# A change to a kernel

A Trainium2 kernel in raw Bass. Each change is traced through the code before it is run; then its result is given, and at the end why.

## The inputs

The reference program's inputs, by name, type and shape:

~~~text
x: float32 [8, 256, 256]
ctx_1024: float32 [8, 256, 256]
L0_xattn_Wq: float32 [256, 256]
L0_xattn_bq: float32 [256]
L0_xattn_Wk: float32 [256, 256]
L0_xattn_bk: float32 [256]
L0_xattn_Wv: float32 [256, 256]
L0_xattn_bv: float32 [256]
L0_xattn_Wo: float32 [256, 256]
L0_xattn_bo: float32 [256]
L0_ffn_router_w1: float32 [256, 128]
L0_ffn_router_w2: float32 [128, 16]
L0_ffn_w1: float32 [16, 256, 512]
L0_ffn_w2: float32 [16, 256, 512]
L0_ffn_w3: float32 [16, 512, 256]
L1_xattn_Wq: float32 [1024, 256]
L1_xattn_bq: float32 [1024]
L1_xattn_Wk: float32 [1024, 256]
L1_xattn_bk: float32 [1024]
L1_xattn_Wv: float32 [1024, 256]
L1_xattn_bv: float32 [1024]
L1_xattn_Wo: float32 [256, 1024]
L1_ffn_router_w: float32 [8, 256]
L1_ffn_w1: float32 [256, 3072]
L1_ffn_w2: float32 [3072, 256]
L2_ffn_ln_gamma: float32 [256]
L2_ffn_ln_beta: float32 [256]
L2_ffn_fc1_q: int32 [256, 1024]
L2_ffn_fc1_scales: float32 [2, 1024]
L2_ffn_fc1_bias: float32 [1024]
L2_ffn_fc2_q: int32 [1024, 256]
L2_ffn_fc2_scales: float32 [8, 256]
L2_ffn_fc2_bias: float32 [256]
L3_xattn_in_proj_weight: float32 [768, 256]
L3_xattn_in_proj_bias: float32 [768]
L3_xattn_out_proj_weight: float32 [256, 256]
L3_xattn_out_proj_bias: float32 [256]
L3_ffn_weight: float32 [256, 256]
L3_ffn_bias: float32 [256]
~~~

## The kernel

This version passes the check below. Parts that the changes do not touch are left out, as marked.

~~~python
from contextlib import ExitStack
import concourse.bass as bass
from concourse import mybir
P = 128
F32 = mybir.dt.float32
F32R = mybir.dt.float32r
I32 = mybir.dt.int32
U32 = mybir.dt.uint32
ALU = mybir.AluOpType
ACT = mybir.ActivationFunctionType
AX = mybir.AxisListType
B, S, D = 8, 256, 256
TILES = B * S // P
KC = D // P
TB = S // P
EPS = 1e-5
BANK = 512
def first(n):
    return isinstance(n, int) and n == 0
# ... lines 20 to 24 left out
def norm_stats(nc, dve, src, sem, buf, tile0, n, count, at=0):
    for j in range(n):
        last = nc.vector.bn_stats(buf.stats[:, at + j, :], src[:, tile0 + j, :])
    last.then_inc(sem["stats"], 1)
    dve.wait_ge(sem["stats"], count + 1)
    nc.vector.memset(buf.veps[:, at:at + n], EPS)
    for j in range(n):
        last = nc.vector.bn_aggr(buf.mv[:, at + j, :], buf.stats[:, at + j, :])
    last.then_inc(sem["aggr"], 1)
    dve.wait_ge(sem["aggr"], count + 1)
    nc.vector.tensor_tensor(buf.veps[:, at:at + n], buf.veps[:, at:at + n], buf.mv[:, at:at + n, 1], ALU.add).then_inc(sem["veps"], 1)
def norm_rstd(nc, pool, chip, sem, buf, n, count, at=0):
    pool.wait_ge(sem["veps"], count + 1)
    nc.gpsimd.tensor_tensor(buf.rstd[:, at:at + n], buf.veps[:, at:at + n], chip.minus_half[:, 0:n], ALU.pow).then_inc(sem["rstd"], 1)
def norm_apply(nc, dve, src, sem, buf, tile0, n, count, out, sem_out, at=0):
    dve.wait_ge(sem["rstd"], count + 1)
    for j in range(n):
        last = nc.vector.tensor_scalar(out[:, j, :], src[:, tile0 + j, :], buf.mv[:, at + j, 0:1], buf.rstd[:, at + j:at + j + 1],
                                       ALU.subtract, ALU.mult)
    last.then_inc(sem_out, 1)
def early_norms(nc):
    at = -(-nc.sbuf_base // 32) * 32
# ... lines 47 to 70 left out
    norm_apply(nc, dve, chip.x, sem, chip.early, g * GT, GT, g, chip.early.hn[:, g * GT:(g + 1) * GT, :], sem["hn"], g * GT)
def stage_semaphores(nc, chip, stage, names):
    sems = {name: nc.alloc_semaphore(name=f"{stage}_{name}") for name in names.split()}
    chip.sems.this_stage += sems.values()
    return sems
# ... lines 76 to 85 left out
def norm_buffers(nc, ctx, stage, n):
    buf = Bufs()
    buf.stats = ctx.enter_context(nc.sbuf_tensor(f"{stage}_stats", [P, n, 6], F32))
    buf.mv = ctx.enter_context(nc.sbuf_tensor(f"{stage}_mv", [P, n, 2], F32))
    buf.veps = ctx.enter_context(nc.sbuf_tensor(f"{stage}_veps", [P, n], F32))
    buf.rstd = ctx.enter_context(nc.sbuf_tensor(f"{stage}_rstd", [P, n], F32))
    return buf
def head_attention(nc, chip, stage, w, prefetch):
    H, HD = 16, 64
    SCALE = HD ** -0.5
    E = H * HD
    NCH = E // P
# ... lines 98 to 100 left out
    NPROB = 4
    NPB = 2
    LAG = 3
    CPR = BANK // S
    NKQ = NCH // CPR
    NV = TB * E // BANK
# ... lines 107 to 114 stand in the diff
    PER = [len(rounds[k::NPB]) for k in range(NPB)]
    def unit(u):
        c, qt = divmod(u, TB)
        return c, (2 * c, 2 * c + 1), qt
    def rows(h):
        return (slice(0, HD), slice(HD, P)) if h % 2 == 0 else (slice(HD, P), slice(0, HD))
# ... lines 121 to 127 stand in the diff
    with ExitStack() as ctx:
        def sb(name, shape, dt=F32):
            return ctx.enter_context(nc.sbuf_tensor(f"{stage}_{name}", shape, dt))
        def pb(name, shape):
            return ctx.enter_context(nc.psum_tensor(f"{stage}_{name}", shape, F32))
        nb = norm_buffers(nc, ctx, stage, TB)
        hn = sb("hn", [P, TB, D])
        hT_hi, hT_lo = sb("hT_hi", [P, KC, S], F32R), sb("hT_lo", [P, KC, S], F32R)
        ctxT = sb("ctxT", [P, KC, S])
        ctx_hi, ctx_lo = sb("ctx_hi", [P, KC, S], F32R), sb("ctx_lo", [P, KC, S], F32R)
        fresh = {what: [sb(f"{what}_fresh_{n}", [P, CPR, S], F32R) for n in ("hi", "lo")] for what in "kq"}
        k_hi = sb("k_hi", [P, H, S], F32R)
        k_lo = sb("k_lo", [P, H, S], F32R)
        q2 = sb("q2", [P, H, S], F32R)
        vb = sb("vb", [P, TB, E])
        prob = sb("prob", [P, NPROB, 2, S])
        probT = sb("probT", [P, 2, KC, 2, S])
        oT_hi = sb("oT_hi", [P, NCH, TB, P], F32R)
        oT_lo_late = sb("oT_lo", [P, NCH - w.oT_early, TB, P], F32R)
        nmax = sb("nmax", [P, NPROB, 2])
        rsum = sb("rsum", [P, NPROB, 2])
        rinv = sb("rinv", [P, NPROB, 2])
        ps_score = [pb(f"score{i}", [P, 2, S]) for i in range(NB)]
        ps_T = [pb(f"T{i}", [P, KC, 2, P]) for i in range(2)]
        ps_o = [pb(f"o{i}", [P, S]) for i in range(2)]
        ps_p = [pb(f"proj{i}", [P, BANK]) for i in range(NPB)]
        sem = stage_semaphores(nc, chip, stage,
                   "stats aggr veps rstd hn zeros proj0 proj1 out ctx ctx_hi ctx_lo hT_hi hT_lo k_hi k_lo "
                   "q_hi q_lo vb score nmax prob rinv probn T probT pv oT oT_lo Wo_hi Wo_lo xadd wload x x_rest "
                   "k_placed0 k_placed1 k_placed2 k_placed3 q_placed0 q_placed1 q_placed2 q_placed3 e_stats e_aggr e_veps e_rstd e_hn")
# ... lines 158 to 165 stand in the diff
        def consumed(f, name):
            if name == "hT":
                return sem["hT_lo"], f + 1
            what, i = name
            if what == "v":
                return sem["vb"], f * NV + i + 1
            return sem[what + "_lo"], f * NCH + (i + 1) * CPR
# ... lines 173 to 176 left out
        def _(sp):
            def context(f):
                if not first(f):
                    sp.wait_ge(sem["ctx_lo"], f)
                for kc in range(KC):
                    sp.dma_start(ctxT[:, kc, :], chip.ctxT_dram[kc * P:(kc + 1) * P, bass.ds(f * S, S)]).then_inc(sem["ctx"], 16)
            context(0)
            for s in range(chip.x_early, GROUPS):
# ... lines 185 to 198 stand in the diff
                    for name, f in rounds_at(s, b, more, delay=1):
                        if name != "hT" and name[0] != "v":
                            place(f, *name)
                    if s == LAG + 2 and part is not None:
# ... lines 203 to 211 stand in the diff
                places(b, True, b - 1 if b - 1 < prefetch.early_parts else None)
            n += prefetch.early_parts
            places(B - 1, False)
            sp.wait_ge(sem["vb"], B * NV)
            n += prefetch.behind(sp, sem["wload"])
            sp.wait_ge(sem["wload"], 16 * n)
# ... lines 218 to 228 stand in the diff
                return ps_p[r % NPB]
            def front(f, name):
                if name == "hT":
                    pe.wait_ge(sem["hn"], f + 1)
                else:
                    if name == ("k", 0):
                        pe.wait_ge(sem["ctx_lo"], f + 1)
                    if name == ("q", 0):
                        pe.wait_ge(sem["hT_lo"], f + 1)
                    W, W_hi, W_lo = weights[name[0]]
                ps = claim(f, name)
# ... lines 240 to 244 left out
                elif name[0] == "v":
                    half, j = divmod(name[1], TB)
# ... lines 247 to 250 left out
                else:
                    hi, lo = (ctx_hi, ctx_lo) if name[0] == "k" else (hT_hi, hT_lo)
# ... lines 253 to 259 left out
            def scores(b, u):
# ... lines 261 to 264 left out
                after(pe, sem["prob"], b * NU + u + 1 - NB)
# ... lines 266 to 269 left out
                last.then_inc(sem["score"], 1)
            def transposes(b, u):
                pe.wait_ge(sem["probn"], b * NU + u + 1)
                after(pe, sem["probT"], b * NU + u - 1)
# ... lines 274 to 276 left out
                last.then_inc(sem["T"], 1)
            def weighted_values(b, c):
                if c % (NCH // 2) == 0:
                    pe.wait_ge(sem["vb"], b * NV + (1 if c == 0 else 2) * TB)
                pe.wait_ge(sem["probT"], b * NU + TB * (c + 1))
# ... lines 282 to 294 left out
                after(pe, sem["xadd"], b)
# ... lines 296 to 302 left out
            def batch(b, more):
                for s in range(NU):
                    scores(b, s)
                    if s >= LAG:
                        transposes(b, s - LAG)
                    elif not first(b):
                        transposes(b - 1, NU + s - LAG)
                    if s == OUT_STEP and not first(b):
# ... lines 311 to 313 left out
                    elif s <= LAG and (NU + s - LAG) % TB == 0 and not first(b):
                        weighted_values(b - 1, (NU + s - LAG) // TB - 1)
                    for name, f in rounds_at(s, b, more):
# ... lines 317 to 323 stand in the diff
            batch(B - 1, False)
            for u in range(NU - LAG, NU + 1):
                if u < NU:
# ... lines 327 to 331 left out
        def _(dve):
            def context_low(f):
                dve.wait_ge(sem["ctx_hi"], f + 1)
# ... lines 335 to 354 stand in the diff
                elif name[0] == "v":
                    place_v(f, name[1])
                else:
                    for c in range(name[1] * CPR, (name[1] + 1) * CPR):
                        low_part(name[0], f, c)
            def largest(b, u):
                dve.wait_ge(sem["score"], b * NU + u + 1)
                nc.vector.tensor_reduce(nmax[:, u % NPROB, :], ps_score[u % NB][:, :, :], AX.X, ALU.max, negate=True).then_inc(sem["nmax"], 1)
            def normalise(b, u):
                dve.wait_ge(sem["prob"], b * NU + u + 1)
                nc.vector.reciprocal(rinv[:, u % NPROB, :], rsum[:, u % NPROB, :]).then_inc(sem["rinv"], 1)
                dve.wait_ge(sem["rinv"], b * NU + u + 1)
                for i in range(2):
                    last = nc.vector.tensor_scalar(prob[:, u % NPROB, i, :], prob[:, u % NPROB, i, :], rinv[:, u % NPROB, i:i + 1], None, ALU.mult)
# ... lines 369 to 373 left out
            def add(b):
                dve.wait_ge(sem["out"], b + 1)
                xt = chip.x[:, bass.ds(b * TB, TB), :]
                nc.vector.tensor_tensor(xt, xt, ps_p[OUT][:, :].rearrange("p (j d) -> p j d", j=TB), ALU.add).then_inc(sem["xadd"], 1)
# ... lines 378 to 386 left out
                            dve.wait_ge(sem["vb"], B * NV)
                        early_stats(nc, dve, chip, e_sem, g)
            def batch(b, more):
                for s in range(NU):
# ... lines 391 to 401 left out
                    if more and s == 0:
                        if first(b):
                            for back in chip.x_back[1:]:
                                dve.wait_ge(back, 16)
                        norm_stats(nc, dve, chip.x, sem, nb, (b + 1) * TB, TB, b + 1)
                    if more and s == 2:
                        norm_apply(nc, dve, chip.x, sem, nb, (b + 1) * TB, TB, b + 1, hn, sem["hn"])
                    if s == OUT_STEP + 1 and not first(b):
                        add(b - 1)
                    if not more:
                        norms_ahead(s)
                    if more and s == CTX_STEP:
# ... lines 414 to 421 stand in the diff
            with dve.Fori(1, B - 1) as b:
                batch(b, True)
            batch(B - 1, False)
# ... lines 425 to 430 left out
        def _(act):
            def context_high(f):
                act.wait_ge(sem["ctx"], 16 * KC * (f + 1))
                if not first(f):
                    act.wait_ge(*projected(f - 1, ("v", NV - 1)))
# ... lines 436 to 452 stand in the diff
                elif name[0] in "kq":
                    for c in range(name[1] * CPR, (name[1] + 1) * CPR):
                        high_part(name[0], f, c)
            def exponentials(b, u):
                act.wait_ge(sem["nmax"], b * NU + u + 1)
                for i in range(2):
                    last = nc.scalar.activation(prob[:, u % NPROB, i, :], ps_score[u % NB][:, i, :], ACT.Exp,
                                                bias=nmax[:, u % NPROB, i:i + 1], accum_out=rsum[:, u % NPROB, i:i + 1])
                last.then_inc(sem["prob"], 1)
            def keep_probT(b, u):
                c, hh, qt = unit(u)
                act.wait_ge(sem["T"], b * NU + u + 1)
                if qt == 0:
                    after(act, sem["pv"], b * NCH + c - 1)
                nc.scalar.copy(probT[:, c % 2, :, :, qt * P:(qt + 1) * P], ps_T[u % 2][:, :, :, :]).then_inc(sem["probT"], 1)
            def keep_output(b, c):
                act.wait_ge(sem["pv"], b * NCH + c + 1)
                nc.scalar.activation(oT_hi[:, c, :, :], ps_o[c % 2][:, :].rearrange("p (q s) -> p q s", q=TB), ACT.Identity,
                                     bias=w.bv[:, c:c + 1]).then_inc(sem["oT"], 1)
            def batch(b, more):
                for s in range(NU):
                    for name, f in rounds_at(s, b, more, delay=1):
                        read_round(f, name)
                    if s >= LAG:
                        keep_probT(b, s - LAG)
                    elif not first(b):
                        keep_probT(b - 1, NU + s - LAG)
                    exponentials(b, s)
                    if s > LAG and (s - LAG) % TB == 0:
                        keep_output(b, (s - LAG) // TB - 1)
                    elif s <= LAG and (NU + s - LAG) % TB == 0 and not first(b):
# ... lines 484 to 497 stand in the diff
            batch(B - 1, False)
            for u in range(NU - LAG, NU + 1):
                if u < NU:
                    keep_probT(B - 1, u)
                if u % TB == 0:
                    keep_output(B - 1, u // TB - 1)
        @block.gpsimd
# ... lines 505 to 512 stand in the diff
                norm_rstd(nc, pool, chip, sem, nb, TB, f)
            for g in range(chip.early_groups):
                early_rstd(nc, pool, chip, e_sem, g)
def narrow_head_attention(nc, chip, stage, w, prefetch, late=(), x_rest=(), linear=None, out=None, start=()):
    H, HD = 16, 16
    SCALE = HD ** -0.5
    E = H * HD
    NCH = E // P
    NPAIR = H // 2
    NT = B * NPAIR
    PPU = 4
# ... lines 524 to 529 left out
    NPT = 4
    NO = 4
    NV = 3
    NPROJ = 3
    LAG = 7
    HALF = 64
    K1, K2 = 3 * HD, 3 * HD + 2
    STRIP = 2 * HD
# ... lines 538 to 545 left out
    BLOCK, TOP, TINY = 32, 7.5, 1e-30
# ... lines 547 to 569 left out
    with ExitStack() as ctx:
        def sb(name, shape, dt=F32):
            return ctx.enter_context(nc.sbuf_tensor(f"{stage}_{name}", shape, dt))
        def pb(name, shape):
            return ctx.enter_context(nc.psum_tensor(f"{stage}_{name}", shape, F32))
        nb = norm_buffers(nc, ctx, stage, TB)
        hn = sb("hn", [P, TB, D])
        hT_hi, hT_lo = sb("hT_hi", [P, KC, S], F32R), sb("hT_lo", [P, KC, S], F32R)
        ctxT = sb("ctxT", [P, KC, S])
# ... lines 579 to 581 left out
        k_hi, k_lo, q_hi, q_lo = (sb(n, [P, NCH, S], F32R) for n in ("k_hi", "k_lo", "q_hi", "q_lo"))
        qa, ka = (sb(n, [P, RING, PPU, S], F32R) for n in ("qa", "ka"))
        vb = sb("vb", [P, NV, TB, H, STRIP])
        row_of_ones = sb("row_of_ones", [K2 - K1, S], F32R)
        probT = sb("probT", [P, NPT, 2, KC, S])
# ... lines 587 to 589 left out
        nmax = sb("nmax", [P, 2, TB, 2 * PPU])
        m_hi, m_lo = (sb(n, [2 * PPU, 2, S], F32R) for n in ("m_hi", "m_lo"))
        rinv = sb("rinv", [P, 2, 2 * TB * PPU])
# ... lines 593 to 600 left out
        sem = stage_semaphores(nc, chip, stage,
                               "stats aggr veps rstd hn ones bq W_hi W_lo ctx ctx_hi ctx_lo xbias wload late x_next x_rest "
                               "row_of_ones ka_ones x_first ident k_raw q_raw v_raw consts hTp qp kp vp mTp OTp BTp outp hT_hi hT_lo q_hi q_lo k_hi k_lo vb m_hi m_lo rinv on oT xadd "
                               "score nmax st exp pv osb qrow0 qrow1 qrow2 qrow3 krow0 krow1 krow2 krow3 mrow0 mrow1"
                               + (" e_stats e_aggr e_veps e_rstd e_hn" if start else "")
                               + (" l_stats l_aggr l_veps l_rstd l_hn amax qscale iscale v grid unit low big t_ up upp step rows_ "
# ... lines 607 to 610 left out
        consumed = {"hT": "hT_lo", "q": "q_lo", "k": "k_lo", "v": "vb", "mT": "m_lo", "OT": "on", "BT": "oT", "out": "xadd", "XT": "kept", "lin": "l_xadd"}
        ROWS = 2 * 3 * 16
        def placed(kind, u):
            return sem[f"{kind}row{u % RING}"], ROWS * (u // RING + 1)
        def three(a_hi, a_lo, b_hi, b_lo):
            return [(a, b, kc) for a, b in ((a_hi, b_hi), (a_hi, b_lo), (a_lo, b_hi)) for kc in range(KC)]
        def bank(kind, n):
            return ps_proj[BANK_OF[kind, n]]
        block = ctx.enter_context(nc.Block())
        @block.sync
        def _(sp):
# ... lines 622 to 625 left out
            def place(kind, u, parts=(0, 1, 2)):
                f, c = divmod(u, UPB)
                hi, lo, to = (q_hi, q_lo, qa) if kind == "q" else (k_hi, k_lo, ka)
                sp.wait_ge(sem[kind + "_lo"], f + 1)
                for t, part in enumerate((hi, lo, hi) if kind == "q" else (hi, hi, lo)):
                    for i in range(2 if t in parts else 0):
                        row = i * HALF + t * HD
                        sp.dma_start(to[row:row + HD, u % RING, :, :].bitcast(F32),
                                     part[i * HALF:(i + 1) * HALF, c, :].bitcast(F32)).then_inc(placed(kind, u)[0], 16)
# ... lines 635 to 672 left out
                    pe.wait_ge(sem["hn"], n + 1)
# ... lines 674 to 681 left out
                        pe.wait_ge(sem["hT_lo"], n + 1)
# ... lines 683 to 693 left out
                    pe.wait_ge(sem["nmax"], 2 * PPU * (n + 1))
# ... lines 695 to 733 left out
                        pe.wait_ge(sem["nmax"], 2 * (T - 1) + i + 1)
# ... lines 735 to 752 left out
                    last_s.then_inc(sem["score"], 1)
# ... lines 754 to 758 left out
                    pe.wait_ge(sem["vb"], f + 1)
# ... lines 760 to 785 left out
                dve.wait_ge(sem["hT_hi"], f + 1)
                nc.vector.tensor_tensor(hT_lo[:, :, :], bank("hT", f)[:, :].rearrange("p (k s) -> p k s", k=KC),
                                        hT_hi[:, :, :].bitcast(F32), ALU.subtract).then_inc(sem["hT_lo"], 1)
            def low_part(kind, f):
                lo, hi, bias = (k_lo, k_hi, w.bk) if kind == "k" else (q_lo, q_hi, w.bq)
                dve.wait_ge(sem[kind + "_hi"], f + 1)
# ... lines 792 to 806 left out
                nc.vector.reciprocal(rinv[:, u % 2, :], heads[:, :, HD]).then_inc(sem["rinv"], 1)
                after(dve, sem["BTp"], u - 1)
                dve.wait_ge(sem["rinv"], u + 1)
                nc.vector.tensor_tensor(on[:, u % 2, :, :].rearrange("p q (h d) -> p (q h) d", d=HD), heads[:, :, 0:HD],
                                        rinv[:, u % 2, :].unsqueeze(2).to_broadcast([P, 2 * TB * PPU, HD]), ALU.mult).then_inc(sem["on"], 1)
            def largest(t, i):
                u, j = divmod(t, PPU)
                if i == 0 and j == 0:
                    after(dve, sem["mTp"], u - 1)
                dve.wait_ge(sem["score"], 2 * t + i + 1)
                nc.vector.tensor_reduce(nmax[:, u % 2, :, i * PPU + j], ps_s[i][:, :, :], AX.X, ALU.max, negate=True).then_inc(sem["nmax"], 1)
            def add(b):
                if w.bo is not None:
                    dve.wait_ge(sem["xbias"], b + 1)
                dve.wait_ge(sem["outp"], b + 1)
                xt = chip.x[:, b * TB:(b + 1) * TB, :]
                nc.vector.tensor_tensor(xt, xt, bank("out", b)[:, :].rearrange("p (j d) -> p j d", j=TB), ALU.add).then_inc(sem["xadd"], 1)
# ... lines 824 to 845 left out
                    dve.wait_ge(sem["xadd"], i)
# ... lines 847 to 852 left out
                        dve.wait_ge(sem["wload"], 32)
# ... lines 854 to 911 left out
                        after(dve, sem["hTp"], f)
                        norm_apply(nc, dve, chip.x, sem, nb, f * TB, TB, f, hn, sem["hn"])
# ... lines 914 to 942 left out
                act.wait_ge(sem["hTp"], f + 1)
                after(act, sem["qp"], f)
                nc.scalar.copy(hT_hi[:, :, :], bank("hT", f)[:, :].rearrange("p (k s) -> p k s", k=KC)).then_inc(sem["hT_hi"], 1)
# ... lines 946 to 955 left out
                last.then_inc(sem[kind + "_hi"], 1)
# ... lines 957 to 1009 left out
            def place_first_queries():
                act.wait_ge(sem["q_hi"], 1)
                for t in (0, 2):
                    for i in range(2):
                        row = i * HALF + t * HD
                        act.dma_start(qa[row:row + HD, 0, :, :].bitcast(F32),
                                      q_hi[i * HALF:(i + 1) * HALF, 0, :].bitcast(F32)).then_inc(placed("q", 0)[0], 16)
# ... lines 1017 to 1049 left out
                    loads = prefetch(act, sem["wload"])
            act.wait_ge(sem["wload"], 16 * loads)
# ... lines 1052 to 1063 left out
                    pool.wait_ge(sem["hn"], b + 1)
# ... lines 1065 to 1067 left out
            def context_low(f):
                pool.wait_ge(sem["ctx_hi"], f + 1)
                nc.gpsimd.tensor_tensor(ctx_lo[:, :, :], ctxT[:, :, :], ctx_hi[:, :, :].bitcast(F32), ALU.subtract).then_inc(sem["ctx_lo"], 1)
# ... lines 1071 to 1113 left out
def expert_choice_ffn(nc, chip, stage, w, prefetch, heads):
# ... lines 1115 to 1122 left out
    with ExitStack() as ctx:
# ... lines 1124 to 1127 left out
        sb("early", [P, chip.early.words])
        nb, hn = chip.early, chip.early.hn
        E_G = chip.early_groups
        hT = sb("hT", [P, KC, B * S])
        routerT = sb("routerT", [P, B * S])
        prob = sb("prob", [P, S])
        nmax = sb("nmax", [P, 1])
        rsum = sb("rsum", [P, 1])
        rinv = sb("rinv", [P, 1])
        best = sb("best", [P, CAP])
        place = sb("place", [P, CAP], U32)
# ... lines 1139 to 1145 left out
        rows = hn[:, 0:2 * SLOTS, :].rearrange("p (q s) d -> p q s d", q=2)
        z = hn[:, 2 * SLOTS:4 * SLOTS, :].rearrange("p (q s) d -> p q s d", q=2)
        rowsT_hi, rowsT_lo = (sb(f"rowsT_{n}", [P, KC, SN], F32R) for n in ("hi", "lo"))
# ... lines 1149 to 1159 left out
        sem = stage_semaphores(nc, chip, stage,
                   "stats aggr veps rstd hn hTp hT hidden routerT logit top next nmax exp slotp slot "
                   "saved heads_hi heads_lo rows_due gathered0 gathered1 rowsTp rowsT up gate y y_hi y_lo rowsT_lo W_hi W_lo down weighted added wload raw")
# ... lines 1163 to 1173 left out
                    sp.wait_ge(sem["hn"], g - E_G + 1)
# ... lines 1175 to 1178 left out
                sp.dma_start(w.raw, chip.experts_dram[bass.ds(e * P, P), :]).then_inc(sem["raw"], 16)
# ... lines 1180 to 1190 left out
            def transpose_h(g):
                if g >= E_G:
                    pe.wait_ge(sem["hn"], g - E_G + 1)
                for kc in range(KC):
                    after(pe, sem["hT"], (g - 1) * KC + kc + 1)
                    for j in range(GT):
                        last = nc.tensor.transpose(ps_T[kc][:, j * P:(j + 1) * P], hn[:, g * GT + j, kc * P:(kc + 1) * P], chip.ident[:, :])
                    last.then_inc(sem["hTp"], 1)
# ... lines 1199 to 1375 left out
        def _(act):
            def keep_hT(g):
                for kc in range(KC):
                    act.wait_ge(sem["hTp"], g * KC + kc + 1)
                    nc.scalar.copy(hT[:, kc, g * GN:(g + 1) * GN], ps_T[kc][:, :]).then_inc(sem["hT"], 1)
# ... lines 1381 to 1478 left out
def context_attention(nc, chip, stage, prefetch, w, q):
    with ExitStack() as ctx:
        def sb(name, shape, dt=F32):
            return ctx.enter_context(nc.sbuf_tensor(f"{stage}_{name}", shape, dt))
        def pb(name, shape):
            return ctx.enter_context(nc.psum_tensor(f"{stage}_{name}", shape, F32))
        nb = norm_buffers(nc, ctx, stage, TB)
        hn = sb("hn", [P, TB, D])
        hT = sb("hT", [P, KC, S])
        ctxT = sb("ctxT", [P, KC, B * S])
        ctxr = sb("ctxr", [P, TILES, D])
        prob = sb("prob", [P, TB, S])
        probT = sb("probT", [P, KC, TB, P])
        nmax = sb("nmax", [P, TB])
        rsum = sb("rsum", [P, TB])
        rinv = sb("rinv", [P, TB])
        ps_h = pb("h", [P, KC, S])
# ... lines 1496 to 1502 stand in the diff
            def context(f):
                after(sp, sem["ctxT"], 16 * KC * f)
                after(sp, sem["ctxr"], 16 * f)
                for kc in range(KC):
                    sp.dma_start(ctxT[:, kc, bass.ds(f * S, S)], chip.ctxT_dram[kc * P:(kc + 1) * P, bass.ds(f * S, S)]).then_inc(sem["ctxT"], 16)
                sp.dma_start(ctxr[:, bass.ds(f * TB, TB), :], chip.ctx_dram[bass.ds(f * S, S), :].rearrange("(t p) d -> p t d", p=P)).then_inc(sem["ctxr"], 16)
# ... lines 1509 to 1511 left out
            for f in range(B):
                context(f)
                if f == B - 4:
                    raw = prefetch.first(sp, sem["raw"])
            sp.wait_ge(sem["ctxT"], 16 * KC * B)
            sp.wait_ge(sem["ctxr"], 16 * B)
            rest = prefetch.rest(sp, sem["wload"])
            sp.wait_ge(sem["raw"], 16 * raw)
            sp.wait_ge(sem["wload"], 16 * rest)
        @block.tensor
        def _(pe):
            def transpose_h(f):
                pe.wait_ge(sem["hn"], f + 1)
                after(pe, sem["hT"], f)
                for j in range(TB):
                    for kc in range(KC):
                        last = nc.tensor.transpose(ps_h[:, kc, j * P:(j + 1) * P], hn[:, j, kc * P:(kc + 1) * P], chip.ident[:, :])
                last.then_inc(sem["hTp"], 1)
            def scores(f):
                pe.wait_ge(sem["ctxT"], 16 * KC * (f + 1))
                pe.wait_ge(sem["hT"], f + 1)
                after(pe, sem["prob"], f - 1)
# ... lines 1534 to 1537 left out
                last.then_inc(sem["score"], 1)
            def transpose_prob(b):
                pe.wait_ge(sem["prob"], b + 1)
                after(pe, sem["probT"], b)
                for qt in range(TB):
                    for kc in range(KC):
                        last = nc.tensor.transpose(ps_T[:, kc, qt, :], prob[:, qt, kc * P:(kc + 1) * P], chip.ident[:, :])
                last.then_inc(sem["T"], 1)
            def values(b):
                pe.wait_ge(sem["ctxr"], 16 * (b + 1))
                pe.wait_ge(sem["probT"], b + 1)
                after(pe, sem["xadd"], b)
                for qt in range(TB):
                    for kc in range(KC):
                        last = nc.tensor.matmul(ps_o[:, qt, :], probT[:, kc, qt, :], ctxr[:, b * TB + kc, :], start=(kc == 0), stop=(kc == KC - 1))
# ... lines 1553 to 1570 stand in the diff
                        xt = chip.x[:, t, :]
                        last = nc.vector.scalar_tensor_tensor(xt, chip.pair_out[:, i, t, :], chip.share[:, i, t:t + 1], xt, ALU.mult, ALU.add)
                    last.then_inc(sem["taken"], 1)
                    dve.wait_ge(sem["taken"], 2 * f + i + 1)
            def stats(f):
                norm_stats(nc, dve, chip.x, sem, nb, f * TB, TB, f)
            def norm(f):
                after(dve, sem["hTp"], f)
                norm_apply(nc, dve, chip.x, sem, nb, f * TB, TB, f, hn, sem["hn"])
            def largest(f):
                dve.wait_ge(sem["score"], f + 1)
                nc.vector.tensor_reduce(nmax[:, :], ps_s[f % 2][:, :, :], AX.X, ALU.max, negate=True).then_inc(sem["nmax"], 1)
            def invert(b):
                dve.wait_ge(sem["prob"], b + 1)
                after(dve, sem["xadd"], b)
                nc.vector.reciprocal(rinv[:, :], rsum[:, :]).then_inc(sem["rinv"], 1)
            def add(b):
                dve.wait_ge(sem["rinv"], b + 1)
                dve.wait_ge(sem["out"], b + 1)
                for j in range(TB):
                    xt = chip.x[:, b * TB + j, :]
                    last = nc.vector.scalar_tensor_tensor(xt, ps_o[:, j, :], rinv[:, j:j + 1], xt, ALU.mult, ALU.add)
                last.then_inc(sem["xadd"], 1)
            for f in range(2):
                take(f)
# ... lines 1596 to 1625 stand in the diff
                nc.scalar.mul(hT[:, :, :], ps_h[:, :, :], float(D) ** -0.5).then_inc(sem["hT"], 1)
            def keep_prob(b):
                act.wait_ge(sem["nmax"], b + 1)
                after(act, sem["T"], b)
                after(act, sem["rinv"], b)
                for qt in range(TB):
                    last = nc.scalar.activation(prob[:, qt, :], ps_s[b % 2][:, qt, :], ACT.Exp, bias=nmax[:, qt:qt + 1],
                                                accum_out=rsum[:, qt:qt + 1])
                last.then_inc(sem["prob"], 1)
            def keep_probT(b):
                act.wait_ge(sem["T"], b + 1)
                nc.scalar.copy(probT[:, :, :, :], ps_T[:, :, :, :]).then_inc(sem["probT"], 1)
            for k, done in enumerate(chip.scattered):
                act.wait_ge(done, chip.all_scattered[k])
# ... lines 1640 to 1650 stand in the diff
            q.high_weights(act, 0)
# ... lines 1652 to 1662 stand in the diff
GROUPS = TILES // GT
def quantised_front(nc, chip, ctx, stage, w):
    q = Bufs()
    F = 1024
    NF = F // P
    def sb(name, shape, dt=F32):
        return ctx.enter_context(nc.sbuf_tensor(f"{stage}_{name}", shape, dt))
    def pb(name, shape):
        return ctx.enter_context(nc.psum_tensor(f"{stage}_{name}", shape, F32))
    def semaphores(stage, names):
        return {name: nc.alloc_semaphore(name=f"{stage}_{name}") for name in names.split()}
    q.na = norm_buffers(nc, ctx, stage + "a", GT)
    q.nb = norm_buffers(nc, ctx, stage + "b", GT)
# ... lines 1676 to 1686 left out
    def transpose_h(pe, g):
        pe.wait_ge(sem["hn"], g + 1)
        for kc in range(KC):
            after(pe, sem["hT"], g * KC + kc + 1 - KC)
            for j in range(GT):
                last = nc.tensor.transpose(q.ps_h[kc][:, j * P:(j + 1) * P], q.hn[:, j, kc * P:(kc + 1) * P], chip.ident[:, :])
            last.then_inc(sem["hTp"], 1)
    def dequantise(n):
        raw, scale = ((w.q1, w.s1), (w.q2, w.s2))[n]
        nc.vector.scalar_tensor_tensor(q.W[n][:, :, :], raw, -128.0, scale, ALU.add, ALU.mult).then_inc(sem["dequant"], 1)
# ... lines 1697 to 1699 left out
    def low_h(dve, g):
        for kc in range(KC):
            dve.wait_ge(sem["hT_hi"], g * KC + kc + 1)
            nc.vector.tensor_tensor(q.hT_lo[:, kc, :], q.hT[:, kc, :], q.hT_hi[:, kc, :].bitcast(F32), ALU.subtract).then_inc(sem["hT_lo"], 1)
# ... lines 1704 to 1714 left out
    def keep_hT(act, g):
        for kc in range(KC):
            act.wait_ge(sem["hTp"], g * KC + kc + 1)
            after(act, sem["up"], g * NF)
            nc.scalar.activation(q.hT[:, kc, :], q.ps_h[kc][:, :], ACT.Identity, bias=w.beta[:, kc:kc + 1],
                                 scale=w.gamma[:, kc:kc + 1]).then_inc(sem["hT"], 1)
        for kc in range(KC):
            act.wait_ge(sem["hT"], g * KC + kc + 1)
            nc.scalar.copy(q.hT_hi[:, kc, :], q.hT[:, kc, :]).then_inc(sem["hT_hi"], 1)
# ... lines 1724 to 1726 left out
def quantised_ffn(nc, chip, stage, w, prefetch, q):
    F = 1024
    NF = F // P
    with ExitStack() as ctx:
        def sb(name, shape, dt=F32):
            return ctx.enter_context(nc.sbuf_tensor(f"{stage}_{name}", shape, dt))
        def pb(name, shape):
            return ctx.enter_context(nc.psum_tensor(f"{stage}_{name}", shape, F32))
        na, h, hT_hi, hT_lo, sa, sem = q.na, q.h, q.hT_hi, q.hT_lo, q.sa, q.sem
# ... lines 1736 to 1790 left out
            def add(g):
                dve.wait_ge(sem["xres"], g + 1)
                for i in range(2):
                    dve.wait_ge(sem["down"], g * 2 + i + 1)
                    xt = chip.x[:, bass.ds(g * GT + 2 * i, 2), :]
                    nc.vector.scalar_tensor_tensor(xt, ps_z[i][:, :, :], 0.5, xt, ALU.mult, ALU.add).then_inc(sem["xadd"], 1)
# ... lines 1797 to 1946 left out
            def transpose_h(g):
                if g >= E_G:
                    pe.wait_ge(sem["hn"], g - E_G + 1)
                for kc in range(KC):
                    after(pe, sem["hT"], (g - 1) * KC + kc + 1)
                    for j in range(GT):
                        last = nc.tensor.transpose(ps_T[kc][:, j * P:(j + 1) * P], hn[:, g * GT + j, kc * P:(kc + 1) * P], chip.ident[:, :])
                    last.then_inc(sem["hTp"], 1)
# ... lines 1955 to 1973 left out
            def invert():
                for c in range(NP):
                    if c % (NP // EQ) == 0:
                        pe.wait_ge(sem["col"], c // (NP // EQ) + 1)
                    last = nc.tensor.matmul(ps_pair, col[:, c, :], tile_of[:, c, :, :], start=(c == 0), stop=(c == NP - 1))
                last.then_inc(sem["pair"], 1)
# ... lines 1980 to 2159 left out
            def keep_hT(g):
                after(act, sem["routed"], g - 1)
                for kc in range(KC if g < GROUPS - 1 else 1):
                    act.wait_ge(sem["hTp"], g * KC + kc + 1)
                    nc.scalar.copy(hT[:, g % 2, kc, :], ps_T[kc][:, :]).then_inc(sem["hT"], 1)
# ... lines 2165 to 2479 left out
~~~

## The check

Each version is built for the chip and then run in the instruction-level simulator with its race detector on. The run must end, and the outputs must be finite and agree with the reference within bounds. A version can fail by a data race, a semaphore race, a deadlock, NaN or inf, wrong values, a read of memory that it has not written, or a refusal by the build. The simulator fills memory that was never written with NaN and refuses most reads of bytes that still belong to an earlier tile. The race detector takes semaphore waits and drains, with what follows from them, as order. Queue order serves between TensorE's matmuls and transposes, except in the row-tile case below; on another engine it does not order a compute instruction's write after an earlier compute instruction's read, whatever the distance. It also counts as data races, when nothing orders them, two engines on one PSUM bank and 32-partition quadrant, reads included; two matmuls from different row tiles of one tiling mode into one bank and quadrant; and two Pool instructions in which different Q7 cores both read or both write the same 16 partitions, the cores being counted from each operand's start partition. A wait on an engine's compute instruction covers its earlier compute instructions. Most reads of SBUF or PSUM bytes last written under another tensor's name are refused, padding included.

## Change 1, to the kernel above

~~~diff
--- before.py
+++ after.py
@@ -107,8 +107,9 @@
     STEP = {"hT": 6, ("k", 0): 7, ("q", 0): 8, ("k", 1): 10, ("q", 1): 11, ("v", 0): 12, ("k", 2): 13, ("v", 1): 14, ("q", 2): 15,
             ("k", 3): NU + 1, ("q", 3): NU + 2, ("v", 2): NU + LAG, ("v", 3): NU + LAG + 1}
     rounds = list(STEP)
-    early = ["hT", ("k", 0), ("q", 0)]
-    FIRST_STEP = {("k", 1): 0, ("q", 1): 0, ("v", 0): 1, ("k", 2): 1, ("v", 1): 2, ("q", 2): 2, ("k", 3): 3, ("q", 3): 3, ("v", 2): 4, ("v", 3): 4}
+    early = [("k", 0), "hT", ("v", 0), ("q", 0), ("v", 1), ("k", 1)]
+    FIRST_STEP = {("q", 1): 0, ("k", 2): 1, ("q", 2): 2, ("k", 3): 3, ("q", 3): 3, ("v", 2): 4, ("v", 3): 4}
+    first_rounds = early + list(FIRST_STEP)
     OUT_STEP = LAG + 2
     CTX_STEP = LAG + 3
     OUT = len(rounds) % NPB
@@ -121,7 +122,7 @@
     COPIES = {"k": 6, "q": 4}
     def rounds_at(s, b, more, delay=0):
         if first(b):
-            own = [name for name in rounds if name in FIRST_STEP and FIRST_STEP[name] + delay == s]
+            own = [name for name in first_rounds if name in FIRST_STEP and FIRST_STEP[name] + delay == s]
         else:
             own = [name for name in rounds if STEP[name] + delay == NU + s]
         return [(name, b) for name in own] + [(name, b + 1) for name in rounds if more and STEP[name] + delay == s]
@@ -158,8 +159,12 @@
         e_sem = {name: sem["e_" + name] for name in "stats aggr veps rstd hn".split()}
         weights = {"k": (w.WkT, w.Wk_hi, w.Wk_lo), "q": (w.WqT, w.Wq_hi, w.Wq_lo), "v": (w.WvT, w.Wv_hi, w.Wv_lo)}
         proj = (sem["proj0"], sem["proj1"])
+        def order(f):
+            return first_rounds if first(f) else rounds
+        def bank(f, name):
+            return ps_p[order(f).index(name) % NPB]
         def projected(f, name):
-            r = rounds.index(name)
+            r = order(f).index(name)
             return proj[r % NPB], f * PER[r % NPB] + r // NPB + 1
         def placed(f, what, i):
             return sem[f"{what}_placed{i}"], 16 * COPIES[what] * (f + 1)
@@ -185,14 +190,14 @@
                 sp.wait_ge(chip.landed[s], 16)
                 sp.dma_start(chip.x[:, s * GT:(s + 1) * GT, :], chip.x_rows.rearrange("(t p) d -> p t d", p=P)[:, s * GT:(s + 1) * GT, :]).then_inc(chip.x_back[s], 16)
             context(1)
-            def place(f, what, i):
+            def place(f, what, i, parts=("hi", "lo")):
                 sp.wait_ge(sem[what + "_lo"], f * NCH + (i + 1) * CPR)
                 hi, lo = fresh[what]
                 for half in range(2):
                     own, other = rows(half)
                     heads = slice(2 * CPR * i + half, 2 * CPR * (i + 1), 2)
                     copies = [(k_hi, own, hi), (k_hi, other, hi), (k_lo, own, lo)] if what == "k" else [(q2, own, hi), (q2, other, lo)]
-                    for to, at, part in copies:
+                    for to, at, part in copies if len(parts) == 2 else copies[1:]:
                         sp.dma_start(to[at, heads, :].bitcast(F32), part[own, :, :].bitcast(F32)).then_inc(placed(f, what, i)[0], 16)
             def places(b, more, part=None):
                 for s in range(NU):
@@ -203,9 +208,9 @@
                         prefetch.part(sp, sem["wload"], part)
                     if s == CTX_STEP and b + 2 < B:
                         context(b + 2)
-            sp.wait_ge(sem["zeros"], 1)
-            for what in "kq":
-                place(0, what, 0)
+            place(0, "k", 0)
+            place(0, "q", 0, parts=("lo",))
+            place(0, "k", 1)
             places(0, True)
             n = prefetch.beside(sp, sem["wload"])
             for b in range(1, B - 1):
@@ -218,11 +223,11 @@
         @block.tensor
         def _(pe):
             def claim(f, name):
-                r = rounds.index(name)
+                r = order(f).index(name)
                 if r >= NPB:
-                    pe.wait_ge(*consumed(f, rounds[r - NPB]))
+                    pe.wait_ge(*consumed(f, order(f)[r - NPB]))
                 elif not first(f):
-                    last_of_bank = rounds[r::NPB][-1]
+                    last_of_bank = order(f - 1)[r::NPB][-1]
                     pe.wait_ge(*consumed(f - 1, last_of_bank))
                     if r == OUT:
                         after(pe, sem["xadd"], f - 1)
@@ -317,7 +322,7 @@
                         front(f, name)
             for name in early:
                 front(0, name)
-            pe.wait_ge(sem["zeros"], 1)
+            pe.wait_ge(sem["zeros"], 2)
             batch(0, True)
             with pe.Fori(1, B - 1) as b:
                 batch(b, True)
@@ -335,20 +340,20 @@
                 nc.vector.tensor_tensor(ctx_lo[:, :, :], ctxT[:, :, :], ctx_hi[:, :, :].bitcast(F32), ALU.subtract).then_inc(sem["ctx_lo"], 1)
             def hT_low(f):
                 dve.wait_ge(sem["hT_hi"], f + 1)
-                nc.vector.tensor_tensor(hT_lo[:, :, :], ps_p[0][:, :].rearrange("p (k s) -> p k s", k=KC), hT_hi[:, :, :].bitcast(F32),
+                nc.vector.tensor_tensor(hT_lo[:, :, :], bank(f, "hT")[:, :].rearrange("p (k s) -> p k s", k=KC), hT_hi[:, :, :].bitcast(F32),
                                         ALU.subtract).then_inc(sem["hT_lo"], 1)
             def low_part(what, f, c):
                 if c % CPR == 0:
                     dve.wait_ge(sem[what + "_hi"], f * NCH + c + CPR)
-                k, o = rounds.index((what, c // CPR)) % NPB, c % CPR
+                ps, o = bank(f, (what, c // CPR)), c % CPR
                 (hi, lo), bias = fresh[what], (w.bk if what == "k" else w.bq)
-                nc.vector.scalar_tensor_tensor(lo[:, o, :], ps_p[k][:, o * S:(o + 1) * S], bias[:, c:c + 1], hi[:, o, :].bitcast(F32),
+                nc.vector.scalar_tensor_tensor(lo[:, o, :], ps[:, o * S:(o + 1) * S], bias[:, c:c + 1], hi[:, o, :].bitcast(F32),
                                                ALU.add, ALU.subtract).then_inc(sem[what + "_lo"], 1)
             def place_v(f, i):
                 dve.wait_ge(*projected(f, ("v", i)))
-                k, (half, j) = rounds.index(("v", i)) % NPB, divmod(i, TB)
+                half, j = divmod(i, TB)
                 at = slice(half * BANK, (half + 1) * BANK)
-                nc.vector.tensor_copy(vb[:, j, at], ps_p[k][:, :]).then_inc(sem["vb"], 1)
+                nc.vector.tensor_copy(vb[:, j, at], bank(f, ("v", i))[:, :]).then_inc(sem["vb"], 1)
             def read_round(f, name):
                 if name == "hT":
                     hT_low(f)
@@ -414,8 +419,8 @@
                         context_low(b + 1)
             dve.wait_ge(chip.x_back[0], 16)
             norm_stats(nc, dve, chip.x, sem, nb, 0, TB, 0)
+            context_low(0)
             norm_apply(nc, dve, chip.x, sem, nb, 0, TB, 0, hn, sem["hn"])
-            context_low(0)
             for name in early:
                 read_round(0, name)
             batch(0, True)
@@ -436,17 +441,17 @@
                 nc.scalar.copy(ctx_hi[:, :, :], ctxT[:, :, :]).then_inc(sem["ctx_hi"], 1)
             def hT_high(f):
                 act.wait_ge(*projected(f, "hT"))
-                nc.scalar.copy(hT_hi[:, :, :], ps_p[0][:, :].rearrange("p (k s) -> p k s", k=KC)).then_inc(sem["hT_hi"], 1)
+                nc.scalar.copy(hT_hi[:, :, :], bank(f, "hT")[:, :].rearrange("p (k s) -> p k s", k=KC)).then_inc(sem["hT_hi"], 1)
             def high_part(what, f, c):
                 act.wait_ge(*projected(f, (what, c // CPR)))
-                k, o = rounds.index((what, c // CPR)) % NPB, c % CPR
+                ps, o = bank(f, (what, c // CPR)), c % CPR
                 if o == 0:
                     if c > 0:
                         act.wait_ge(*placed(f, what, c // CPR - 1))
                     elif not first(f):
                         act.wait_ge(*placed(f - 1, what, NKQ - 1))
                 hi, bias = fresh[what][0], (w.bk if what == "k" else w.bq)
-                nc.scalar.activation(hi[:, o, :], ps_p[k][:, o * S:(o + 1) * S], ACT.Identity, bias=bias[:, c:c + 1]).then_inc(sem[what + "_hi"], 1)
+                nc.scalar.activation(hi[:, o, :], ps[:, o * S:(o + 1) * S], ACT.Identity, bias=bias[:, c:c + 1]).then_inc(sem[what + "_hi"], 1)
             def read_round(f, name):
                 if name == "hT":
                     hT_high(f)
@@ -484,14 +489,25 @@
                         keep_output(b - 1, (NU + s - LAG) // TB - 1)
                     if more and s == CTX_STEP:
                         context_high(b + 1)
-            for h in range(2):
+            def zeros(h):
                 own, other = rows(h)
                 finite = chip.ident[other, :].unsqueeze(1).unsqueeze(1).to_broadcast([HD, NCH, KC, P])
-                last = nc.scalar.activation(k_lo[other, :, :].rearrange("p (c h) (a b) -> p c h a b", h=2, b=P)[:, :, h, :, :], finite, ACT.Copy, scale=0.0)
-            last.then_inc(sem["zeros"], 1)
+                nc.scalar.activation(k_lo[other, :, :].rearrange("p (c h) (a b) -> p c h a b", h=2, b=P)[:, :, h, :, :], finite, ACT.Copy,
+                                     scale=0.0).then_inc(sem["zeros"], 1)
+            def place_first_queries():
+                act.wait_ge(sem["q_hi"], CPR)
+                for half in range(2):
+                    own, other = rows(half)
+                    act.dma_start(q2[own, slice(half, 2 * CPR, 2), :].bitcast(F32),
+                                  fresh["q"][0][own, :, :].bitcast(F32)).then_inc(placed(0, "q", 0)[0], 16)
             context_high(0)
+            zeros(0)
             for name in early:
                 read_round(0, name)
+                if name == "hT":
+                    zeros(1)
+                if name == ("q", 0):
+                    place_first_queries()
             batch(0, True)
             with act.Fori(1, B - 1) as b:
                 batch(b, True)
@@ -505,8 +521,8 @@
         def _(pool):
             chip.sems.clear_last_stage(nc)
             norm_rstd(nc, pool, chip, sem, nb, TB, 0)
+            norm_rstd(nc, pool, chip, sem, nb, TB, 1)
             nc.gpsimd.tensor_copy(w.Wo_hi, w.WoT).then_inc(sem["Wo_hi"], 1)
-            norm_rstd(nc, pool, chip, sem, nb, TB, 1)
             pool.wait_ge(sem["Wo_hi"], 1)
             nc.gpsimd.tensor_tensor(w.Wo_lo, w.WoT, w.Wo_hi.bitcast(F32), ALU.subtract).then_inc(sem["Wo_lo"], 1)
             with pool.Fori(2, B) as f:
@@ -1496,7 +1512,8 @@
         ps_s = [pb(f"s{i}", [P, TB, S]) for i in range(2)]
         ps_T = pb("T", [P, KC, TB, P])
         ps_o = pb("o", [P, TB, D])
-        sem = stage_semaphores(nc, chip, stage, "stats aggr veps rstd hn hTp hT score nmax prob T probT rinv out xadd ctxT ctxr wload raw taken")
+        sem = stage_semaphores(nc, chip, stage, "stats aggr veps rstd hn hTp hT score nmax prob T probT rinv out xadd ctxT ctxr wload raw shared paired taken")
+        DIRECT = 4
         block = ctx.enter_context(nc.Block())
         @block.sync
         def _(sp):
@@ -1553,18 +1570,27 @@
                 last.then_inc(sem["out"], 1)
             transpose_h(0)
             scores(0)
-            for b in range(B - 1):
-                transpose_h(b + 1)
-                scores(b + 1)
+            transpose_h(1)
+            for b in range(B):
                 transpose_prob(b)
+                if b + 1 < B:
+                    scores(b + 1)
+                if b + 2 < B:
+                    transpose_h(b + 2)
                 values(b)
                 if b == 5:
                     q.transpose_h(pe, 0)
-            transpose_prob(B - 1)
-            values(B - 1)
         @block.vector
         def _(dve):
+            def take_sum(f):
+                dve.wait_ge(sem["paired"], f - DIRECT + 1)
+                xt = chip.x[:, f * TB:(f + 1) * TB, :]
+                nc.vector.tensor_tensor(xt, xt, chip.pair_out[:, 0, f * TB:(f + 1) * TB, :], ALU.add).then_inc(sem["taken"], 1)
+                dve.wait_ge(sem["taken"], DIRECT + f + 1)
             def take(f):
+                if f >= DIRECT:
+                    take_sum(f)
+                    return
                 dve.wait_ge(chip.y_back[f], 32)
                 for i in range(2):
                     for t in range(f * TB, (f + 1) * TB):
@@ -1596,30 +1622,42 @@
                 stats(f)
                 norm(f)
             largest(0)
-            for b in range(B - 2):
-                take(b + 2)
-                invert(b)
-                stats(b + 2)
+            take(2)
+            stats(2)
+            norm(2)
+            invert(0)
+            take(3)
+            for b in range(B - 1):
                 largest(b + 1)
-                norm(b + 2)
+                if b + 3 < B:
+                    stats(b + 3)
+                if b == B - 2:
+                    dve.wait_ge(sem["raw"], 16 * 4)
+                    q.dequantise(0)
                 add(b)
+                if b == B - 2:
+                    q.low_h(dve, 0)
+                invert(b + 1)
+                if b + 3 < B:
+                    norm(b + 3)
+                if b + 4 < B:
+                    take(b + 4)
                 if b == 2:
                     norm_stats(nc, dve, chip.x, q.sa, q.na, 0, GT, 0)
                 if b == 3:
                     q.norm_x(dve, 0)
                 if b == 4:
                     q.norm_h(dve, 0)
-            invert(B - 2)
-            largest(B - 1)
-            dve.wait_ge(sem["raw"], 16 * 4)
-            q.dequantise(0)
-            add(B - 2)
-            q.low_h(dve, 0)
-            invert(B - 1)
             q.low_weights(dve, 0)
             add(B - 1)
         @block.scalar
         def _(act):
+            def weigh_pairs(f):
+                act.wait_ge(chip.y_back[f], 32)
+                for i in range(2):
+                    for t in range(f * TB, (f + 1) * TB):
+                        last = nc.scalar.activation(chip.pair_out[:, i, t, :], chip.pair_out[:, i, t, :], ACT.Copy, scale=chip.share[:, i, t:t + 1])
+                last.then_inc(sem["shared"], 1)
             def keep_hT(f):
                 act.wait_ge(sem["hTp"], f + 1)
                 after(act, sem["score"], f)
@@ -1640,11 +1678,16 @@
             for f in range(1, B):
                 chip.fetch_pairs(act, f)
             keep_hT(0)
+            keep_hT(1)
+            keep_prob(0)
             for b in range(B):
+                keep_probT(b)
+                if b + DIRECT < B:
+                    weigh_pairs(b + DIRECT)
                 if b + 1 < B:
-                    keep_hT(b + 1)
-                keep_prob(b)
-                keep_probT(b)
+                    keep_prob(b + 1)
+                if b + 2 < B:
+                    keep_hT(b + 2)
                 if b == 6:
                     act.wait_ge(sem["raw"], 16 * 4)
                     q.keep_hT(act, 0)
@@ -1652,11 +1695,17 @@
         @block.gpsimd
         def _(pool):
             chip.sems.clear_last_stage(nc)
+            def pair(f):
+                pool.wait_ge(sem["shared"], f - DIRECT + 1)
+                these = slice(f * TB, (f + 1) * TB)
+                nc.gpsimd.tensor_tensor(chip.pair_out[:, 0, these, :], chip.pair_out[:, 0, these, :], chip.pair_out[:, 1, these, :], ALU.add).then_inc(sem["paired"], 1)
             for f in range(B):
+                if f >= 3 and f + 1 < B:
+                    pair(f + 1)
                 norm_rstd(nc, pool, chip, sem, nb, TB, f)
-                if f == 4:
+                if f == 5:
                     norm_rstd(nc, pool, chip, q.sa, q.na, GT, 0)
-                if f == 5:
+                if f == 6:
                     norm_rstd(nc, pool, chip, q.sem, q.nb, GT, 0)
 GT = 4
 GN = GT * P
~~~

### Trace

1. Hunks in order.
- `early`, `FIRST_STEP`, `first_rounds`: batch 0 gets its own round order.
- `rounds_at`: filters `first_rounds` for f=0.
- `order`, `bank`, `projected`: round index and PSUM bank now depend on f.
- `place(parts)`: SP can omit the first q copy. SP drops its `zeros` wait and places k0, q0 (lo only) and k1.
- `claim`: uses `order`. PE waits `zeros` 2.
- `hT_low`, `low_part`, `place_v`, `hT_high`, `high_part`: read `bank(f, …)`.
- DVE runs `context_low(0)` before `norm_apply`. ACT splits zeros and issues q DMAs. Pool moves `norm_rstd` 1 ahead of `Wo_hi`.
- `context_attention`: new semaphores `shared` and `paired`. PE, DVE and ACT loops are skewed. ACT weighs pairs and Pool sums them for f≥4. The q `norm_rstd` calls move one f later.

2. Banks at f=0. With NCH=8, CPR=2, NKQ=4 and NV=4, `first_rounds` is k0,hT,v0,q0,v1,k1,q1,k2,q2,k3,q3,v2,v3, which is 13 entries as in `rounds`, so PER=[7,6] still holds. Even indices take bank 0: k0,v0,v1,q1,q2,q3,v3. Odd indices take bank 1: hT,q0,k1,k2,k3,v2. Each claim waits for r-2: v0 on k_lo 2, q0 on hT_lo 1, v1 on vb 1, k1 on q_lo 2, q1 on vb 2, k2 on k_lo 4. Each name's counts rise in issue order.

3. Handover to f=1: hT (bank 0) waits on `order(0)[0::2][-1]`=v3, vb 4; k0 (bank 1) waits on v2, vb 3. In the Fori, f-1 is the loop value b, so `first` is false and `rounds` is used; b is at least 1, so that is right. OUT=1 and the out projection first runs in batch 1, with normal order. The increment at the end of `front` is in left-out lines.

4. Does v0 before q0 miss `hT_lo`? v is not printed with its operand, but `context_high` waits `projected(f - 1, ("v", NV - 1))` before rewriting `ctx_hi`, so v reads ctx, covered by k0's wait on `ctx_lo`. That f=0 wait is index 12, proj0, 7, the last of that bank; k3 sits earlier on PE.

5. Early rounds for a cycle. ACT: k0 high, hT high, zeros(1), q0 high, q DMAs, then k1 high, which waits k_placed0≥96. SP issues six copies after k_lo 2, which DVE gives after k0. SP then waits q_lo 2, then k_lo 4. PE's q0 needs hT_lo; DVE gives it after k0. No wait points backward. `norm_apply` needs rstd, from Pool's first `norm_rstd`; `context_low(0)` before it needs only ACT's first copy.

6. Was SP's `zeros` wait needed? place writes `k_lo[own]` for heads of its half; zeros(h) writes `k_lo[other]` for heads of parity h. For parity 0 these are rows 0–63 and rows 64–127 of the even heads; parity 1 is the reverse. Byte sets are disjoint, and only scores need both. PE waits `zeros` 2 before `batch(0, True)`, and two increments exist. Closed.

7. q0 copies: SP's `copies[1:]` gives `(q2, other, lo)` twice, ACT gives `own, hi` twice: 4×16=64, equal to 16*COPIES. ACT waits q_hi≥2 before reading fresh hi. Can fresh be overwritten early? q1's `high_part` waits `placed(0,"q",0)`=64, which only all four copies can meet; DVE's lo write follows q_hi, hence that wait. Shapes are [64,2,256] on both sides, fp32 after bitcast, with SP and ACT both HWDGE queues per the Trainium skill's DMA page.

8. Batch 0: q1 at PE step 0, read by ACT and SP at step 1; k2 at 1/2; q2 at 2/3; k3,q3 at 3/4; v2,v3 at 4/5. PE's q3 claim at s=3 needs q2's q_lo. ACT's s=3 q2 read waits q_placed1, from SP at s=2 order, before any ACT step needing a later PE round. v2 waits k3, v3 waits q3. k1 is no longer in FIRST_STEP, so it is neither projected nor placed twice. DVE's calls sit in left-out lines.

9. Pool: `norm_rstd` 1 waits veps 2, from DVE at s=0 of batch 0. `Wo_hi` follows; Wo_lo already came after that call before the change. No printed batch 0 step waits on Wo; the out projection is skipped for `first(b)`.

10. Context stage, start. DVE: norm 0, norm 1 (hTp 1), largest 0 (score 1), take 2, stats 2, norm 2 (hTp 2), invert 0 (prob 1), take 3. PE: h0, s0, h1, then T0, s1 (hT 2), h2 (hn 3), values 0. ACT: hT0, hT1 (score 1), prob0, probT0, weigh 4, prob1 (nmax 2, T 1, rinv 1), hT2 (hTp 3, score 2). Each wait finds an earlier producer. At b=0 DVE: largest 1, stats 3, add 0, invert 1 (prob 2), norm 3, take 4 (paired 1).

11. Pool in the loop: f=3 does pair(4), needing shared 1, which ACT gives at b=0 after T 1; then rstd 3, which norm(3) awaits. Middle, b=3: norm(6) needs Pool f=6, which first does pair(7) with shared 4, from ACT after T 4; that needs prob 4, from nmax 4 at DVE b=2. The f=5 `q.na` call needs DVE's b=2 end, after norm(5), whose rstd precedes it. The f=6 `q.nb` call waits on the q veps; `norm_x` at b=3 comes before stats(7), and its inside is unprinted.

12. Tail: DVE b=6 does largest 7, raw 64, dequantise, add 6 (out 7), then `low_h`. ACT b=6 does probT6, prob7 (nmax 8, rinv 7 from b=5), then `q.keep_hT`, fed by PE b=5. invert 7 has prob 8. T 8, probT 8, values 7 and add 7 follow.

13. Are single buffers overwritten early?
- nmax: largest(b+1) follows invert(b), which waited prob b+1.
- rsum: keep_prob(b+1) waits rinv b+1.
- rinv: invert(b+1) waits xadd b+1.
- prob: waits T.
- probT: keep_probT(b+1) waits T b+2, and PE placed values(b) before that transpose; a wait on an engine's compute instruction covers its earlier compute instructions.
- hT: keep_hT(b+2) waits score b+2. ps_h: th(f) waits hT f. ps_s[f%2]: waits prob f-1. ps_T: waits probT b. ps_o: waits xadd b.
- hn: norm(b+3) waits hTp b+3.
- mv and rstd: stats(b+3) follows norm(b+2), with the `stats` wait before `bn_aggr`; Pool's rstd waits for veps, issued after that norm.

14. pair_out at f≥4: fetched bytes arrive by `y_back[f]` 32, which ACT waits; four scalings raise `shared` once; Pool waits it, adds in SBUF, raises `paired`; DVE waits f-3. `taken`: f=3 ends at 8, f=4 gives 9 = DIRECT+4+1, f=7 gives 12. `chip.share` is read on ACT without a wait; DVE's printed takes also show none tied to its writer, and that writer is left out. ACT scale as a [P,1] pointer is legal by the skill's ScalarE page. The sum x+(s0·p0+s1·p1) is only reassociated.

15. q group 0 stats at b=2 read x tiles 0–3; invert(3) had waited xadd 3, covering adds 0 and 1.

16. Weighing: no fault appears. The riskiest new access is Pool's in-place pair sum against ACT and DVE, closed by `pool.wait_ge(sem["shared"], f - DIRECT + 1)` and `dve.wait_ge(sem["paired"], f - DIRECT + 1)`. Remaining doubt lies in the writer of `share` and left-out lines. The forecast is a pass.

Verdict before the run: it passes the check (chance of passing: 80 in 100).

### Result

The version passed the check.

## Why change 1 passed

A near version deadlocked:

~~~text
DeadlockException: Deadlock detected!
simulate(): machine quiescent with 24 timeline(s) still parked — deadlock:
  core 0 I-14587: parked on SemWait { wait: SyncWait { sync_type: semaphore, id: 151, ant_name: Some("a4_hn"), wait_mode: sem_ge_imm, wait_value: Some(6), wait_reg: None }, receive_overhead_ns: 12 }
  core 0 I-14829: parked on SemWait { wait: SyncWait { sync_type: semaphore, id: 150, ant_name: Some("a4_rstd"), wait_mode: sem_ge_imm, wait_value: Some(6), wait_reg: None }, receive_overhead_ns: 7 }
[cut]
~~~

From that version to this one:

~~~diff
--- before.py
+++ after.py
@@ -1704,7 +1704,7 @@
                     pair(f + 1)
                 norm_rstd(nc, pool, chip, sem, nb, TB, f)
-                if f == 4:
+                if f == 5:
                     norm_rstd(nc, pool, chip, q.sa, q.na, GT, 0)
-                if f == 5:
+                if f == 6:
                     norm_rstd(nc, pool, chip, q.sem, q.nb, GT, 0)
 GT = 4
~~~

The place most at risk was Pool's loop in `context_attention`. The skew makes DVE run `norm(b + 3)` in trip b, before that trip's `norm_stats(nc, dve, chip.x, q.sa, q.na, 0, GT, 0)` at b=2. So DVE must pass `norm(5)`, which waits `sem["rstd"]` for 6, before it can raise the `veps` of `q.sa`. Pool raises `rstd` to 6 only in its call at f=5.

`if f == 5:` puts the `q.na` call after that call, so the wait points at work already released. In the near version the call stood at f=4: Pool waited for the `q.sa` `veps`, DVE waited for Pool's f=5, and neither could move. The message fits: a wait for `a4_rstd` 6 is likely DVE's `norm(5)`, and `a4_hn` 6 is likely PE's `transpose_h(5)`. Pool's own parked wait is not among the lines printed before the cut.

In the kernel before the change f=4 was safe, since trip b=2 then ran `norm(b + 2)`, which needed only `rstd` 5. The move to `if f == 6:` likely avoids the same cycle with `norm(6)`; the inside of `q.norm_x` is not printed, and that move alone was not run. The rule, each engine taking its own stream in order, comes from the code and the message.

The trace in hindsight. The forecast was right. Step 11 decided it: "The f=5 `q.na` call needs DVE's b=2 end, after norm(5), whose rstd precedes it" is the very order whose loss hung the near version. Step 16 named the pair sum as the riskiest access instead, while the near run shows a hang at the Pool placement.

Step 8 is false where it says "q_placed1, from SP at s=2 order": `("q", 1): 0` with `delay=1` places it at s=1, which is earlier, so the closure stands.

Step 4 inferred v's operand, which stands in left-out lines, from the printed wait in `context_high`; step 8 left DVE's calls to left-out lines, and step 11 the inside of `norm_x`. The pass settles, for the simulator, the open doubt of step 14 over the writer of `chip.share`.

To carry over. When a software pipeline is skewed one trip deeper on one engine, recheck every extra call hung on a fixed trip number in its partner engine: the partner must release what the first engine awaits before it waits for that engine's later work.
